# A change to a kernel

A Trainium2 kernel in raw Bass. Each change is traced through the code before it is run; then its result is given, and at the end why.

## The kernel

This version passes the check below. Parts that the changes do not touch are left out, as marked.

~~~python
from contextlib import ExitStack
import concourse.bass as bass
from concourse import mybir
ALU = mybir.AluOpType
AXIS = mybir.AxisListType
ACT = mybir.ActivationFunctionType
F32 = mybir.dt.float32
BF16 = mybir.dt.bfloat16
F16 = mybir.dt.float16
I32 = mybir.dt.int32
P = 128
TABLES = 0
QUAD = 4
LOAD_TILES = 5
# ... lines 15 to 53 stand in the diff
    E, F = edge.shape
    DEG = z_in.shape[0]
    KZ = DEG // P
    FULL = E // P
    REST = E - FULL * P
    NT = FULL + (REST > 0)
    NQ = -(-NT // QUAD)
    NW = N // NODE_P
    SW = SORT_WINDOWS
    LOC = NODE_P
    ROW, SUM, KEY = F + 2, F + 1, F + 1
    NTP = NQ * QUAD
    NLOAD = FULL // LOAD_TILES
    assert N == NW * NODE_P and NODE_P <= P and NW <= P and F == P and NW == SW
# ... lines 68 to 73 stand in the diff
    edges_in = [(quad0[s + 1] - quad0[s]) * QUAD * P if s + 1 < NS else E - quad0[s] * QUAD * P for s in range(NS)]
# ... lines 75 to 86 stand in the diff
        return sum(1 for c in range(min(n, FULL)) if c // LOAD_TILES % EDGE_SLOTS == slot)
    key_chunks = [(0, 0, HEAD), (0, HEAD, NTP // 2), (0, NTP // 2, NT), (1, 0, NTP // 2), (1, NTP // 2, NT)]
    KEYS = len(key_chunks)
    SRC_KEYS = 3
    assert HEAD >= SEGMENT_QUADS[0] * QUAD
    side = [[] for _ in range(NQ)]
    LAG = INDEX_RING + 2
# ... lines 94 to 103 stand in the diff
    def put(q, item):
        side[q].append(item)
# ... lines 106 to 111 stand in the diff
        put(quad0[1] + i - SRC_KEYS, ("keys", i, 0))
    for s in range(1, NS):
        put(quad0[s] - 4, ("starts", s, 0))
        put(quad0[s] - 3, ("lists", s, 0))
    backlog = [0.0, 0.0, 0.0]
    for q in range(2, NQ):
# ... lines 118 to 120 left out
        left = [x for x in todo["totals"] if x[0] == s + 1]
        if left and q >= quad0[s] + 1:
            for _ in range(min(-(-len(left) // max(1, quad0[s + 1] - 5 - q)), len(left))):
# ... lines 124 to 158 stand in the diff
        hot_dh = sb("hot_dh", [P, COUNT_RING, 2, LOC, 2], BF16)
        hot_dl = sb("hot_dl", [P, COUNT_RING, 2, NW, 2], BF16)
        dst_parts = sb("dst_parts", [P, 2, NTP], BF16)
        gate = sb("gate", [P, 2, 2 * D])
        normed = sb("normed", [P, 2, D])
        hot_w = sb("hot_w", [P, HOT_RING, 2, SW, 2], BF16)
        hot_t = sb("hot_t", [P, COUNT_RING, 2, SW, 2], BF16)
        ident = sb("ident", [P, P])
# ... lines 167 to 183 left out
        lists = sb("lists", [P, 5, SW])
        n_int = sb("n_int", [P, 2, SW], I32)
        cols = sb("cols", [P, 2])
        row_f = counts[:, 0:CMAX]
# ... lines 188 to 198 stand in the diff
        w_sb = sb("w_sb", [P, D])
        stats = sb("stats", [P, 2, 6])
        meanvar = sb("meanvar", [P, NW, 2])
# ... lines 202 to 208 stand in the diff
        ps_rank = bank[0][:, 0:SW * QUAD]
        ps_total = bank[1]
        ps_piece = [bank[2], bank[3], bank[5]]
        iota_ps = bank[4][:, 0:LOC]
        ps_in_count = bank[6][0:LOC, 0:NW]
        ps_sumT = bank[0:2]
        ps_y = bank[6:8]
# ... lines 216 to 218 left out
        s_fill_out = sem("s_fill_out")
        s_edge = [sem(f"s_edge{i}") for i in range(EDGE_SLOTS)]
        s_edge_last = sem("s_edge_last")
        s_x = [sem(f"s_x{i}") for i in range(NW // X_WINDOWS)]
# ... lines 223 to 233 stand in the diff
        s_chain = sem("s_chain")
        s_hot_t = sem("s_hot_t")
        s_snap = sem("s_snap")
        s_sumT = sem("s_sumT")
# ... lines 238 to 246 left out
        s_lists = sem("s_lists")
# ... lines 248 to 250 left out
        s_based = sem("s_based")
        s_index = sem("s_index")
# ... lines 253 to 259 stand in the diff
        s_var = sem("s_var")
        s_root = sem("s_root")
# ... lines 262 to 268 stand in the diff
        s_node = sem("s_node")
        s_y = sem("s_y")
        s_added = sem("s_added")
        def by_partition(ap):
            return ap.rearrange("(p w) d -> p w d", w=NW)
        def wait_scattered(eng, n):
            for slot in range(EDGE_SLOTS):
                if scattered(slot, n):
# ... lines 277 to 311 stand in the diff
            sp.dma_start(src_i[:, 0:FULL], src[0:FULL * P].rearrange("(p t) -> p t", p=P)).then_inc(s_src_in, 16)
            def load_edges(g):
                if g >= EDGE_SLOTS:
                    sp.wait_ge(s_scatter[g % EDGE_SLOTS], 16 * LOAD_TILES * (g // EDGE_SLOTS))
                sp.dma_start(edge_ring[:, g % EDGE_SLOTS, :, 0:F],
                             edge[0:FULL * P, :].rearrange("(p t) f -> p t f", p=P)[
                                 :, g * LOAD_TILES:(g + 1) * LOAD_TILES, :]).then_inc(s_edge[g % EDGE_SLOTS], 16)
# ... lines 319 to 323 left out
            sp.dma_start(edge_last[0:REST, 0:F], edge[FULL * P:E, :]).then_inc(s_edge_last, 16)
            for s in range(NS):
                sp.dma_start(area[s][edges_in[s]:edges_in[s] + rows_in[s], :].rearrange("(p k) f -> p (k f)", p=P),
                             fill[:, 0:ROW_GROUPS[s] * ROW]).then_inc(s_fill_out, 16)
            for k, v in enumerate((cent, vor)):
                sp.dma_start(vec_cols[0:NODE_P, k, :], v.rearrange("(p w) o -> p (w o)", w=NW)).then_inc(s_const_in, 16)
            for k, v in enumerate((w_cent, w_vor, b_cent, b_vor, b_sum)):
# ... lines 331 to 363 stand in the diff
            g.iota(pid[:, :], pattern=[[0, 1]], base=0, channel_multiplier=1,
                   allow_small_or_imprecise_dtypes=True).then_inc(s_made, 1)
            g.iota(iota_n[:, :], pattern=[[1, P]], base=0, channel_multiplier=0,
# ... lines 367 to 371 left out
            for q in range(NQ):
                pool.wait_ge(s_index, q + 1)
                for t in tiles(q):
                    c = q * QUAD + t
                    index = pos_i[:, q % INDEX_RING, t:t + 1]
                    rows = area[segment_of(q)][:, :]
                    if c < FULL:
                        load, slot, at = c // LOAD_TILES, c // LOAD_TILES % EDGE_SLOTS, c % LOAD_TILES
                        if at == 0:
                            pool.wait_ge(s_row_key, load + 1)
                        g.indirect_dma_start(rows, bass.IndirectOffsetOnAxis(index, 0), edge_ring[:, slot, at, :],
                                             None).then_inc(s_scatter[slot], 16)
                    else:
# ... lines 385 to 404 stand in the diff
            chained = [0]
            def mark(ins):
                chained[0] += 1
                ins.then_inc(s_chain, 1)
                return chained[0]
            def need(count):
                dve.wait_ge(s_chain, count)
            def link(ins):
                need(mark(ins))
# ... lines 414 to 483 left out
            def make_lists(s):
# ... lines 485 to 494 left out
                link(v.tensor_tensor_scan(ends, ones_f[:, 0:1].to_broadcast([P, SW]), many, 0.0, ALU.mult, ALU.add))
                link(v.tensor_tensor(begins, ends, many, ALU.subtract))
# ... lines 497 to 504 stand in the diff
                v.tensor_scalar(step[0:SW, 0:C], iota_c[0:SW, 0:C], cols[0:SW, 0:1], None, ALU.is_ge).then_inc(s_step, 1)
                dve.wait_ge(s_first_row, s + 1)
# ... lines 507 to 519 stand in the diff
                if c == 0:
                    dve.wait_ge(s_lists, s + 1)
                dve.wait_ge(s_piece_in[n % PIECE_SLOTS], 16 * (n // PIECE_SLOTS + 1))
                if n >= HOT_SLOTS:
                    dve.wait_ge(s_piece, n - HOT_SLOTS + 1)
                G = ROW_GROUPS[s]
                v.scalar_tensor_tensor(out=hot_n[:, n % HOT_SLOTS, 0:G, :],
                                       in0=iota_ps.unsqueeze(1).to_broadcast([P, G, LOC]),
                                       scalar=wkey[:, s % 2, c:c + 1],
                                       in1=piece_ring[:, n % PIECE_SLOTS, 0:G, KEY:ROW].to_broadcast([P, G, LOC]),
                                       op0=ALU.add, op1=ALU.is_equal).then_inc(s_hot_n, 1)
                if c >= FOLD_LAG:
                    fold(s, c - FOLD_LAG)
# ... lines 533 to 552 stand in the diff
                    dve.wait_ge(s_count, h - COUNT_RING + 1)
                hot_tiles(hot_dl[:, b, :, :, :], dst_parts[:, 1, :], h, NW)
                hot_tiles(hot_dh[:, b, :, :, :], dst_parts[:, 0, :], h, LOC).then_inc(s_hot, 1)
            def indegrees():
                dve.wait_ge(s_count, NQ)
                v.tensor_scalar(deg_i[0:LOC, :], ps_in_count, DEG - 1.0, None, ALU.min).then_inc(s_in_deg, 1)
            def stat(w):
                if w % X_WINDOWS == 0:
# ... lines 561 to 576 stand in the diff
                if w >= 2:
# ... lines 578 to 584 stand in the diff
                last.then_inc(s_pre, 1)
# ... lines 586 to 622 stand in the diff
                hot_tiles(hot_w[:, q % HOT_RING, :, :, :], src_w, q, SW).then_inc(s_hot_w, 1)
            def index(q):
                dve.wait_ge(s_pos, q + 1)
                if q >= INDEX_RING:
                    c0 = (q - INDEX_RING) * QUAD
                    for load in sorted({c // LOAD_TILES for c in range(c0, c0 + QUAD)}):
                        dve.wait_ge(s_scatter[load % EDGE_SLOTS], 16 * LOAD_TILES * (load // EDGE_SLOTS + 1))
                v.tensor_copy(pos_i[:, q % INDEX_RING, :], pos_f[:, q % 4, :]).then_inc(s_index, 1)
# ... lines 631 to 637 left out
            for q in range(NQ):
                if q + 1 < NQ:
                    hot_rows(q + 1)
                for what, s, i in side[q] + (after if q == NQ - 1 else []):
# ... lines 642 to 649 left out
                    elif what == "hist":
                        hist(s)
# ... lines 652 to 674 stand in the diff
            act.wait_ge(s_cleared, 1)
            act.dma_start(src_i[0:REST, FULL:NT], src[FULL * P:E].rearrange("(p t) -> p t", t=1)).then_inc(s_src_in, 16)
            act.dma_start(dst_i[0:REST, FULL:NT], dst[FULL * P:E].rearrange("(p t) -> p t", t=1)).then_inc(s_dst_in, 16)
            def positions(q):
# ... lines 679 to 682 left out
                part = ps_rank.rearrange("p (g w t) -> p g w t", g=2, t=2)
                for t in range(QUAD):
                    last = a.activation(junk[:, t, :], part[:, t // 2, :, t % 2], ACT.Relu, bias=mark_col[:, :],
                                        accum_out=pos_f[:, q % 4, t:t + 1])
                last.then_inc(s_pos, 1)
            def row_keys(g):
                act.wait_ge(s_keys, 1 if (g + 1) * LOAD_TILES <= HEAD else SRC_KEYS)
# ... lines 690 to 712 stand in the diff
                positions(q)
                for g in range(2, NLOAD):
                    if max(0, -(-g * LOAD_TILES // QUAD) - 1) == q:
                        row_keys(g)
                if q == NQ - 2:
                    act.wait_ge(s_edge_last, 16)
# ... lines 719 to 750 stand in the diff
            def add_totals(h, hot):
                s = segment_of(h)
                if h == quad0[s] and s > 0:
                    pe.wait_ge(s_lists, s)
# ... lines 755 to 783 left out
            def rebase(q):
# ... lines 785 to 787 left out
                t_.matmul(ps_rank, unmark_b[:, :], hot, start=False, stop=True, skip_group_check=True).then_inc(s_based, 1)
            def piece(s, c):
# ... lines 790 to 817 stand in the diff
                pe.wait_ge(s_hot, h + 1)
                for t in tiles(h):
                    last = t_.matmul(ps_in_count, hot_dh[:, b, t // 2, :, t % 2], hot_dl[:, b, t // 2, :, t % 2],
                                     start=(h == 0 and t == 0), stop=(h == NQ - 1 and t == len(tiles(h)) - 1))
                last.then_inc(s_count, 1)
            for h in range(quad0[1]):
                totals(h)
            for q in range(NQ):
                rank(q)
                for what, s, i in side[q] + (after if q == NQ - 1 else []):
# ... lines 828 to 831 left out
                    elif what == "hist":
                        count(s)
# ... lines 834 to 847 stand in the diff
    import numpy as _np
    import concourse.bacc as _bacc
# ... lines 850 to 866 left out
~~~

## The check

Each version is built for the chip and then run in the instruction-level simulator with its race detector on. The run must end, and the outputs must be finite and agree with the reference within bounds. A version can fail by a data race, a semaphore race, a deadlock, NaN or inf, wrong values, a read of memory that it has not written, or a refusal by the build. The simulator fills memory that was never written with NaN and refuses most reads of bytes that still belong to an earlier tile.

## Change 1, to the kernel above

~~~diff
--- before.py
+++ after.py
@@ -15,39 +15,44 @@
 EDGE_SLOTS = 6
 NODE_P = 125
 WIDE_P = 112
-STORE_WINDOWS = 6
+STORE_WINDOWS = 5
 X_WINDOWS = 5
 HEAD = 100
 EPS = 1e-5
-SEGMENT_QUADS = (25, 175, 130, 86)
+SEGMENT_QUADS = (25, 185, 125, 81)
 ROW_GROUPS = (2, 2, 2, 2)
 SORT_WINDOWS = 100
 PIECE_SLOTS = 11
 HOT_SLOTS = 6
-STAGE = 2
-STAGES = 6
-AHEAD = 10
-TABLE_SLOTS = 6
+PIECE_AHEAD = 3
+ROWS_LOADED = 4
+GROUPS_LOADED = 8
 FOLD_LAG = 2
 PIECE_BANKS = 3
-GATHERS = 6
-Z_GROUP = 10
-INDEX_RING = 12
+GATHERS = 15
+INDEX_RING = 8
 HOT_RING = 3
 COUNT_RING = 3
 LOAD_AHEAD = 4
+ROW_SLOTS = 55
+REST_STORE = 6
+REST_LOAD = 10
 MARK = 2.0 ** 18
-LOAD_LAG = 10
-COUNT_LAG = LOAD_LAG + 4
-SUM_LAG = COUNT_LAG
-PRODUCT_LAG = SUM_LAG + 2
-ADD_LAG = PRODUCT_LAG + 2
-BUDGET = 5.0
+COUNT_LAG = 3
+TURN_LAG = 4
+PRODUCT_LAG = 5
+BIAS_LAG = 5
+ADD_LAG = 7
+Z_LAG = 9
+BACK = 35
+BACK_LAG = 5
+COUNTED = 2
+BUDGET = 5.1
 BACKLOG = 2.0
-BASE = (0.55, 1.2, 2.5)
+BASE = (0.7, 1.4, 2.5)
 COST = {"keys": (8.0, 0.0, 0.0), "totals": (0.36, 0.4, 0.0), "starts": (2.0, 0.0, 0.0), "lists": (8.0, 2.0, 0.0),
-        "hist": (0.8, 0.8, 0.0), "stats": (0.62, 0.0, 0.0), "degrees": (2.0, 0.0, 0.0), "indegrees": (0.3, 0.0, 0.0),
-        "node": (2.3, 0.0, 1.3), "piece2": (0.83, 0.75, 0.3)}
+        "hist": (0.65, 1.1, 0.0), "stats": (0.62, 0.0, 0.0), "degrees": (2.0, 0.0, 0.0), "indegrees": (0.3, 0.0, 0.0),
+        "clear": (3.5, 0.0, 0.0), "node": (2.3, 0.0, 1.3), "piece2": (0.78, 0.75, 0.0)}
 def gnn_kernel(nc, x, src, dst, edge, cent, vor, z_in, z_out, w_cent, b_cent, w_vor, b_vor, w_sum, b_sum,
                tables, out):
     N, D = x.shape
@@ -68,6 +73,16 @@
     assert NT % QUAD == 1 and REST > 0 and FULL % LOAD_TILES == 0 and DEG % P == 0
     assert NW % X_WINDOWS == 0 and DEG <= 2048 and sum(SEGMENT_QUADS) == NQ and SW * QUAD <= 512
     NS = len(SEGMENT_QUADS)
+    CLEARS = 4
+    GUESTS = NW - ROW_SLOTS
+    assert GUESTS <= ROW_SLOTS and GUESTS % X_WINDOWS == 0 and ROW_SLOTS % X_WINDOWS == 0 and X_WINDOWS == STORE_WINDOWS
+    batches = ((0, GUESTS), (GUESTS, NW))
+    REST_PARTS = GUESTS // X_WINDOWS
+    X_ORDER = list(range(ROW_SLOTS // X_WINDOWS, NW // X_WINDOWS)) + list(range(REST_PARTS, ROW_SLOTS // X_WINDOWS)) + list(
+        range(REST_PARTS))
+    order = [i * X_WINDOWS + w for i in X_ORDER for w in range(X_WINDOWS)]
+    x_quad = [SEGMENT_QUADS[0] + 4 + 2 * j if i >= REST_PARTS else NQ for j, i in enumerate(X_ORDER)]
+    out_quad = [0] * REST_PARTS
     quad0 = [sum(SEGMENT_QUADS[:s]) for s in range(NS + 1)]
     def segment_of(q):
         return max(s for s in range(NS) if quad0[s] <= q)
@@ -75,12 +90,11 @@
     assert max(edges_in) + P < MARK and all(q * QUAD % LOAD_TILES == 0 for q in quad0[:NS])
     rows_in = [P * g for g in ROW_GROUPS]
     GMAX = max(ROW_GROUPS)
-    pieces = [-(-(edges_in[s] // rows_in[s] + SW) // STAGE) * STAGE for s in range(NS)]
+    pieces = [edges_in[s] // rows_in[s] + SW for s in range(NS)]
     piece0 = [sum(pieces[:s]) for s in range(NS + 1)]
     CMAX = max(pieces)
     assert CMAX <= 512
     area = [nc.dram_tensor(f"sorted{s}", (edges_in[s] + rows_in[s], ROW), F32).ap() for s in range(NS)]
-    sums = nc.dram_tensor("sums", (NODE_P, piece0[NS], SUM), F32).ap()
     def tiles(q):
         return range(min(QUAD, NT - q * QUAD))
     def scattered(slot, n):
@@ -94,10 +108,11 @@
     todo = {"totals": [(segment_of(h), ("totals", h, 0)) for h in range(quad0[1], NQ)],
             "piece": [(s, ("piece", s, c)) for s in range(NS - 1) for c in range(pieces[s])],
             "hist": [(0, ("hist", n, 0)) for n in range(NQ)] + [(0, ("indegrees", 0, 0))],
-            "node": [(0, ("degrees", 0, 0))] + [(0, ("node", w, 0)) for w in range(NW + 1)],
-            "stats": [(0, ("stats", w, 0)) for w in range(NW)]}
+            "node": [x for b, (j0, j1) in enumerate(batches) for x in [(0, ("degrees", b, 0))]
+                     + [(0, ("node", j, (j > j0) + 2 * (j < j1))) for j in range(j0, j1 + 1)]],
+            "stats": [(0, ("stats", j, 0)) for j in range(NW)]}
     KEYS1 = quad0[1] + KEYS - SRC_KEYS
-    STATS0 = quad0[1] + 50
+    STATS0 = quad0[1] + 40
     backlog = [0.0, 0.0, 0.0]
     def cost(item):
         return COST[f"piece{ROW_GROUPS[item[1]]}" if item[0] == "piece" else item[0]]
@@ -106,6 +121,8 @@
         for e in range(3):
             backlog[e] += cost(item)[e]
     put(0, ("lists", 0, 0))
+    for i in range(CLEARS):
+        put(2 + 2 * i, ("clear", i, 0))
     for i in range(1, SRC_KEYS):
         put(i - 1, ("keys", i, 0))
     for i in range(SRC_KEYS, KEYS):
@@ -124,35 +141,52 @@
                 put(q, todo["totals"].pop(0)[1])
         left = [x for x in todo["piece"] if x[0] < s]
         if q >= quad0[s] + LAG and left:
-            for _ in range(min(-(-len(left) // max(1, quad0[s + 1] - 4 - q)), len(left))):
+            for _ in range(min(-(-len(left) // max(1, quad0[s + 1] - 3 - q)), len(left))):
                 put(q, todo["piece"].pop(0)[1])
-        if q >= STATS0 and todo["stats"]:
-            put(q, todo["stats"].pop(0)[1])
+        for _ in range(2):
+            j = NW - len(todo["stats"])
+            if j < NW and q >= (STATS0 if j < GUESTS else max(x_quad[j // X_WINDOWS], STATS0) + 12):
+                put(q, todo["stats"].pop(0)[1])
         for line in ("node", "hist"):
-            while q >= KEYS1 and todo[line] and not (line == "node" and todo["stats"]):
-                item = todo[line][0][1]
-                kind = item[0]
+            while q >= KEYS1 and todo[line]:
+                kind, b, part = todo[line][0][1]
+                if kind == "degrees" and NW - len(todo["stats"]) < (GUESTS, NW)[b]:
+                    break
                 if max(backlog[e] + min(COST[kind][e], BUDGET) for e in range(3)) > BUDGET + BACKLOG:
                     break
                 put(q, todo[line].pop(0)[1])
+                if kind == "node" and part % 2 and b % X_WINDOWS == 0 and b <= GUESTS:
+                    out_quad[b // X_WINDOWS - 1] = q + REST_STORE
+                    x_quad[X_ORDER.index(b // X_WINDOWS - 1)] = q + REST_LOAD
                 if kind in ("node", "degrees"):
                     break
     assert not todo["totals"] and not todo["stats"]
     after = [x[1] for kind in ("piece", "hist", "node") for x in todo[kind]]
+    side_ahead = [side[q] for q in range(PIECE_AHEAD, NQ)]
+    side_ahead = [sum(side[0:PIECE_AHEAD + 1], [])] + side_ahead[1:] + [after] + [[] for _ in range(PIECE_AHEAD - 1)]
+    assert len(side_ahead) == NQ
+    ahead = pieces[NS - 1] - SW
+    tail_adds = sorted([(4 + w * (ahead + 10) // ROW_SLOTS if w < ROW_SLOTS else ahead + w - BACK_LAG, "z_in", w)
+                        for w in range(NW)]
+                       + [(ahead + BIAS_LAG + w, "bias", w) for w in range(NW)]
+                       + [(ahead + ADD_LAG + w, "product", w) for w in range(NW)]
+                       + [(ahead + Z_LAG + w, "z_out", w) for w in range(NW)])
+    added = {(kind, w): n + 1 for n, (_, kind, w) in enumerate(tail_adds)}
+    z_order = [(kind, w) for _, kind, w in tail_adds if kind in ("z_in", "z_out")]
     store_start = list(range(0, SW, STORE_WINDOWS)) + [SW]
     with ExitStack() as ctx:
         def sb(name, shape, dt=F32):
             return ctx.enter_context(nc.sbuf_tensor(name, shape, dt))
         def sem(name):
             return ctx.enter_context(nc.semaphore(name))
-        base = sb("base", [P, NW, D])
+        base = sb("base", [P, ROW_SLOTS, D])
+        acc = sb("acc", [P, SW, SUM])
+        assert 6 * NTP <= ROW_SLOTS * D
         work = base[:, :, :].rearrange("p a b -> p (a b)")
         src_i = work[:, 0:NT].bitcast(I32)
         dst_i = work[:, NTP:NTP + NT].bitcast(I32)
         edge_ring = sb("edge_ring", [P, EDGE_SLOTS, LOAD_TILES, ROW])
-        table_ring = edge_ring[:, :, :, :].rearrange("p a b f -> p (a b f)")[:, 0:TABLE_SLOTS * NS * SUM].rearrange(
-            "p (a s n) -> p a s n", s=NS, n=SUM)
-        assert TABLE_SLOTS * NS * SUM <= EDGE_SLOTS * LOAD_TILES * ROW
+        z_rows = edge_ring[:, :, :, :].rearrange("p a b f -> p (a b f)")[:, 0:GATHERS * D].rearrange("p (a n) -> p a n", n=D)
         edge_last = sb("edge_last", [P, ROW])
         key_f = sb("key_f", [P, NTP])
         src_w = sb("src_w", [P, NTP], BF16)
@@ -188,11 +222,8 @@
         step = upto[:, 0:CMAX]
         row_i = sb("row_i", [P, CMAX], I32)
         wkey = sb("wkey", [P, 2, CMAX])
-        same = sb("same", [P, 2, CMAX])
-        last_i = sb("last_i", [P, SW, NS], I32)
         piece_ring = sb("piece_ring", [P, PIECE_SLOTS, GMAX, ROW])
         hot_n = sb("hot_n", [P, HOT_SLOTS, GMAX, LOC])
-        stage = sb("stage", [P, STAGES, STAGE, SUM])
         sumT = sb("sumT", [P, 2, LOC])
         vec_cols = sb("vec_cols", [P, 2, NW])
         rows_b = sb("rows_b", [P, 5, D])
@@ -202,7 +233,6 @@
         rstd = sb("rstd", [P, 3, NW])
         shift = sb("shift", [P, NW])
         deg_i = sb("deg_i", [P, NW], I32)
-        out_count = sb("out_count", [P, NW])
         out_i = sb("out_i", [P, NW], I32)
         fill = piece_ring[:, 0, :, :].rearrange("p k f -> p (k f)")
         bank = [ctx.enter_context(nc.psum_tensor(f"bank{i}", [P, 512], F32)) for i in range(8)]
@@ -223,11 +253,10 @@
         s_scatter = [sem(f"s_scatter{i}") for i in range(EDGE_SLOTS)]
         s_scatter_last = sem("s_scatter_last")
         s_piece_in = [sem(f"s_piece_in{i}") for i in range(PIECE_SLOTS)]
-        s_sum_out = [sem(f"s_sum_out{i}") for i in range(STAGES)]
-        s_table_in = [sem(f"s_table_in{i}") for i in range(TABLE_SLOTS)]
-        s_z_in = [sem(f"s_z_in{i}") for i in range(NW // Z_GROUP)]
-        s_z_out = [sem(f"s_z_out{i}") for i in range(GATHERS)]
-        s_out = sem("s_out")
+        s_z_row = [sem(f"s_z_row{i}") for i in range(GATHERS)]
+        s_out = [sem(f"s_out{i}") for i in range(NW // STORE_WINDOWS)]
+        s_guest_out = [sem(f"s_guest_out{i}") for i in range(REST_PARTS)]
+        s_guest_in = [sem(f"s_guest_in{i}") for i in range(REST_PARTS)]
         s_made = sem("s_made")
         s_cleared = sem("s_cleared")
         s_keys = sem("s_keys")
@@ -253,7 +282,7 @@
         s_row_key = sem("s_row_key")
         s_hot_n = sem("s_hot_n")
         s_piece = sem("s_piece")
-        s_staged = sem("s_staged")
+        s_summed = sem("s_summed")
         s_hot = sem("s_hot")
         s_count = sem("s_count")
         s_mean = sem("s_mean")
@@ -262,7 +291,6 @@
         s_deg = sem("s_deg")
         s_in_deg = sem("s_in_deg")
         s_out_deg = sem("s_out_deg")
-        s_bias = sem("s_bias")
         s_pre = sem("s_pre")
         s_norm = sem("s_norm")
         s_gate = sem("s_gate")
@@ -277,35 +305,29 @@
                     eng.wait_ge(s_scatter[slot], 16 * scattered(slot, n))
             if n > FULL:
                 eng.wait_ge(s_scatter_last, 16)
-        def wait_sums(eng, n):
-            stores = -(-n // STAGE)
-            for b in range(STAGES):
-                if (stores + STAGES - 1 - b) // STAGES:
-                    eng.wait_ge(s_sum_out[b], 16 * ((stores + STAGES - 1 - b) // STAGES))
-        def load_tables(eng, w, segments):
-            if w == 0:
-                wait_scattered(eng, NT)
-            if w >= TABLE_SLOTS:
-                eng.wait_ge(s_sumT, w - TABLE_SLOTS + 1)
-                eng.wait_ge(s_out_deg, w - TABLE_SLOTS + 1)
-            wait_sums(eng, piece0[NS - 1] + edges_in[NS - 1] // rows_in[NS - 1] + w + 1)
-            for s in segments:
-                at = eng.value_load(last_i[0:1, w, s:s + 1], min_val=0, max_val=piece0[NS] - 1)
-                eng.dma_start(table_ring[0:NODE_P, w % TABLE_SLOTS, s, :],
-                              sums[:, bass.ds(at, 1), :].rearrange("p o f -> p (o f)")
-                              ).then_inc(s_table_in[w % TABLE_SLOTS], 16)
-        def load_piece(eng, s, c):
-            n = piece0[s] + c
-            if c == 0 or s == NS - 1 and c == 1:
-                eng.wait_ge(s_fill_out, 16 * NS)
-                wait_scattered(eng, min(quad0[s + 1] * QUAD, NT))
-                eng.wait_ge(s_lists, s + 1)
-            if n >= PIECE_SLOTS:
-                eng.wait_ge(s_piece, n - PIECE_SLOTS + 1)
-            row = eng.value_load(row_i[32 * (s % 2):32 * (s % 2) + 1, c:c + 1], min_val=0, max_val=edges_in[s])
-            eng.dma_start(piece_ring[:, n % PIECE_SLOTS, 0:ROW_GROUPS[s], :].rearrange("p k f -> p (k f)"),
-                         area[s][bass.ds(row, rows_in[s]), :].rearrange("(p k) f -> p (k f)", k=ROW_GROUPS[s])
-                         ).then_inc(s_piece_in[n % PIECE_SLOTS], 16)
+        def loaded(engine, ap, top):
+            return nc.values_load_multi_w_load_instructions(
+                ap, engines=[engine], min_val=0, max_val=top,
+                skip_runtime_bounds_check_because="the lists hold numbers that are clamped to this range when they are made")[1]
+        class Rows:
+            def __init__(self, eng, engine, s):
+                self.eng, self.engine, self.s, self.values = eng, engine, s, []
+            def load(self, c):
+                eng, s = self.eng, self.s
+                n = piece0[s] + c
+                if c == 0:
+                    eng.wait_ge(s_fill_out, 16 * NS)
+                    wait_scattered(eng, min(quad0[s + 1] * QUAD, NT))
+                    eng.wait_ge(s_lists, s + 1)
+                if c % ROWS_LOADED == 0:
+                    self.values = loaded(self.engine, row_i[32 * (s % 2):32 * (s % 2) + 1,
+                                                            c:min(c + ROWS_LOADED, pieces[s])], edges_in[s])
+                if n >= PIECE_SLOTS:
+                    eng.wait_ge(s_piece, n - PIECE_SLOTS + 1)
+                row = self.values[c % ROWS_LOADED]
+                eng.dma_start(piece_ring[:, n % PIECE_SLOTS, 0:ROW_GROUPS[s], :].rearrange("p k f -> p (k f)"),
+                              area[s][bass.ds(row, rows_in[s]), :].rearrange("(p k) f -> p (k f)", k=ROW_GROUPS[s])
+                              ).then_inc(s_piece_in[n % PIECE_SLOTS], 16)
         block = ctx.enter_context(nc.Block())
         @block.sync
         def _(sp):
@@ -331,33 +353,49 @@
                 row = v if k < 2 else v.rearrange("(o d) -> o d", o=1)
                 sp.dma_start(rows_b[:, k, :], row[0].partition_broadcast(P)).then_inc(s_const_in, 16)
             sp.dma_start(w_sb[:, :], w_sum).then_inc(s_const_in, 16)
-            def x_windows(i):
+            def x_windows(j):
+                i = X_ORDER[j]
                 w0, w1 = i * X_WINDOWS, (i + 1) * X_WINDOWS
+                at = w0 % ROW_SLOTS
+                if i < REST_PARTS:
+                    sp.wait_ge(s_guest_out[i], 32)
                 for p0, p1 in ((0, WIDE_P), (WIDE_P, NODE_P)):
-                    sp.dma_start(base[p0:p1, w0:w1, :], by_partition(x)[p0:p1, w0:w1, :]).then_inc(s_x[i], 16)
-            X0 = quad0[1] + 4
+                    sp.dma_start(base[p0:p1, at:at + X_WINDOWS, :], by_partition(x)[p0:p1, w0:w1, :]).then_inc(s_x[j], 16)
+            def guests_out(i):
+                w0 = ROW_SLOTS + i * X_WINDOWS
+                sp.wait_ge(s_node, (i + 1) * X_WINDOWS)
+                for p0, p1 in ((0, WIDE_P), (WIDE_P, NODE_P)):
+                    sp.dma_start(by_partition(out)[p0:p1, w0:w0 + X_WINDOWS, :],
+                                 base[p0:p1, i * X_WINDOWS:(i + 1) * X_WINDOWS, :]).then_inc(s_guest_out[i], 16)
+            def guests_in(i):
+                w0 = ROW_SLOTS + i * X_WINDOWS
+                sp.wait_ge(s_out[i], 32)
+                for p0, p1 in ((0, WIDE_P), (WIDE_P, NODE_P)):
+                    sp.dma_start(base[p0:p1, i * X_WINDOWS:(i + 1) * X_WINDOWS, :],
+                                 by_partition(out)[p0:p1, w0:w0 + X_WINDOWS, :]).then_inc(s_guest_in[i], 16)
+            rows = [Rows(sp, mybir.EngineType.SP, s) for s in range(NS)]
             for q in range(NQ):
                 for g in range(EDGE_SLOTS, NLOAD):
                     if -(-(g - EDGE_SLOTS + 1) * LOAD_TILES // QUAD) + LOAD_AHEAD == q:
                         load_edges(g)
-                if X0 <= q < X0 + 2 * len(s_x) and (q - X0) % 2 == 0:
-                    if q == X0:
-                        sp.wait_ge(s_keys, KEYS)
-                    x_windows((q - X0) // 2)
-                for what, s, i in side[q] + (after if q == NQ - 1 else []):
+                if q == x_quad[0]:
+                    sp.wait_ge(s_keys, KEYS)
+                for j, at in enumerate(x_quad):
+                    if at == q:
+                        x_windows(j)
+                for i, at in enumerate(out_quad):
+                    if at == q:
+                        guests_out(i)
+                for what, s, i in side_ahead[q]:
                     if what == "piece":
-                        load_piece(sp, s, i)
-            ahead = pieces[NS - 1] - SW
-            for c in range(pieces[NS - 1] + LOAD_LAG):
-                if c < pieces[NS - 1] and c % 2 == 0:
-                    load_piece(sp, NS - 1, c)
-                if c >= ahead + LOAD_LAG:
-                    load_tables(sp, c - ahead - LOAD_LAG, range(NS // 2))
-            for w0, w1 in zip(store_start, store_start[1:]):
-                sp.wait_ge(s_added, w1)
-                for p0, p1 in ((0, WIDE_P), (WIDE_P, NODE_P)):
-                    sp.dma_start(by_partition(out)[p0:p1, w0:w1, :], base[p0:p1, w0:w1, :]).then_inc(s_out, 16)
-            sp.wait_ge(s_out, 16 * 2 * (len(store_start) - 1))
+                        rows[s].load(i)
+            for c in range(pieces[NS - 1]):
+                rows[NS - 1].load(c)
+                i, left = divmod(c - ahead - BACK, X_WINDOWS)
+                if left == 0 and 0 <= i < REST_PARTS:
+                    guests_in(i)
+            for stored in s_out:
+                sp.wait_ge(stored, 32)
         @block.gpsimd
         def _(pool):
             g = nc.gpsimd
@@ -385,20 +423,17 @@
                         pool.wait_ge(s_row_key, NLOAD + 1)
                         g.indirect_dma_start(rows, bass.IndirectOffsetOnAxis(index[0:REST, :], 0),
                                              edge_last[0:REST, :], None).then_inc(s_scatter_last, 16)
-            def gather(w, table, index, done):
-                g.indirect_dma_start(base[0:NODE_P, w, :], None, table[:, :],
-                                     bass.IndirectOffsetOnAxis(index[0:NODE_P, w:w + 1], 0),
-                                     compute_op=ALU.add).then_inc(done, 16)
-            pool.wait_ge(s_node, NW)
             pool.wait_ge(s_in_deg, 1)
-            for w in range(NW):
-                gather(w, z_in, deg_i, s_z_in[w // Z_GROUP])
-            for w in range(NW):
-                pool.wait_ge(s_out_deg, w + 1)
-                pool.wait_ge(s_bias, w + 1)
-                if w >= GATHERS:
-                    pool.wait_ge(s_added, w - GATHERS + 1)
-                gather(w, z_out, out_i, s_z_out[w % GATHERS])
+            wait_scattered(pool, NT)
+            for n, (kind, w) in enumerate(z_order):
+                table, index = {"z_in": (z_in, deg_i), "z_out": (z_out, out_i)}[kind]
+                if kind == "z_out":
+                    pool.wait_ge(s_out_deg, w // COUNTED + 1)
+                if n >= GATHERS:
+                    pool.wait_ge(s_added, added[z_order[n - GATHERS]])
+                g.indirect_dma_start(z_rows[0:NODE_P, n % GATHERS, :], None, table[:, :],
+                                     bass.IndirectOffsetOnAxis(index[0:NODE_P, w:w + 1], 0)
+                                     ).then_inc(s_z_row[n % GATHERS], 16)
         @block.vector
         def _(dve):
             v = nc.vector
@@ -497,8 +532,6 @@
                 link(v.scalar_tensor_tensor(out=origin, in0=begins, scalar=-float(rows_in[s]), in1=first,
                                             op0=ALU.mult, op1=ALU.add))
                 v.tensor_copy(change[:, 0:1], origin[:, 0:1])
-                v.tensor_scalar(last_i[:, 0:SW - 1, s], ends[:, 0:SW - 1], piece0[s] - 1.0, None, ALU.add)
-                v.memset(last_i[:, SW - 1:SW, s], piece0[s] + C - 1)
                 v.tensor_tensor(change[:, 1:SW], origin[:, 1:SW], origin[:, 0:SW - 1], ALU.subtract).then_inc(s_list_row, 1)
                 dve.wait_ge(s_list_col, s + 1)
                 link(v.tensor_copy(cols[0:SW, :], ps_total[0:SW, 0:2]))
@@ -507,13 +540,12 @@
                 link(v.scalar_tensor_tensor(out=row_f[:, 0:C], in0=iota_c[:, 0:C], scalar=float(rows_in[s]),
                                             in1=ps_total[:, 0:C], op0=ALU.mult, op1=ALU.add))
                 if s >= 2:
-                    dve.wait_ge(s_staged, piece0[s - 1])
+                    dve.wait_ge(s_summed, piece0[s - 1])
                 at = slice(32 * b, 32 * b + 1)
                 v.tensor_scalar(row_i[at, 0:C], row_f[at, 0:C], float(edges_in[s]), None, ALU.min).then_inc(s_first_taken, 1)
                 dve.wait_ge(s_window_of, s + 1)
-                v.memset(same[:, b, 0:1], 0.0)
-                link(v.tensor_scalar(wkey[:, b, 0:C], ps_total[:, 0:C], -1.0, 256.0, ALU.add, ALU.mult))
-                v.tensor_tensor(same[:, b, 1:C], wkey[:, b, 1:C], wkey[:, b, 0:C - 1], ALU.is_equal).then_inc(s_lists, 1)
+                v.tensor_scalar(row_i[64 + 32 * b:65 + 32 * b, 0:C], ps_total[64 + 32 * b:65 + 32 * b, 0:C], -1.0, None, ALU.add)
+                v.tensor_scalar(wkey[:, b, 0:C], ps_total[:, 0:C], -1.0, 256.0, ALU.add, ALU.mult).then_inc(s_lists, 1)
                 dve.wait_ge(s_lists, s + 1)
             def piece(s, c):
                 n = piece0[s] + c
@@ -533,20 +565,23 @@
                 if c == pieces[s] - 1:
                     for k in range(FOLD_LAG):
                         fold(s, c - FOLD_LAG + 1 + k)
+            groups = []
             def fold(s, c):
                 n = piece0[s] + c
-                b = n // STAGE % STAGES
-                if n % STAGE == 0 and n >= STAGES * STAGE:
-                    dve.wait_ge(s_sum_out[b], 16 * (n // STAGE // STAGES))
+                if c % GROUPS_LOADED == 0:
+                    groups[:] = loaded(mybir.EngineType.DVE, row_i[64 + 32 * (s % 2):65 + 32 * (s % 2),
+                                                                   c:min(c + GROUPS_LOADED, pieces[s])], SW - 1)
                 dve.wait_ge(s_piece, n + 1)
-                to, new = stage[0:LOC, b, n % STAGE, :], ps_piece[n % PIECE_BANKS][0:LOC, 0:SUM]
-                if c == 0:
-                    v.tensor_copy(to, new).then_inc(s_staged, 1)
+                if n == 0:
+                    need(cleared[0])
                 else:
-                    dve.wait_ge(s_staged, n)
-                    v.scalar_tensor_tensor(out=to, in0=stage[0:LOC, (n - 1) // STAGE % STAGES, (n - 1) % STAGE, :],
-                                           scalar=same[0:LOC, s % 2, c:c + 1], in1=new,
-                                           op0=ALU.mult, op1=ALU.add).then_inc(s_staged, 1)
+                    dve.wait_ge(s_summed, n)
+                to = acc[0:LOC, bass.ds(groups[c % GROUPS_LOADED], 1), :].rearrange("p o f -> p (o f)")
+                v.tensor_tensor(to, ps_piece[n % PIECE_BANKS][0:LOC, 0:SUM], to, ALU.add).then_inc(s_summed, 1)
+            cleared = [0]
+            def clear(i):
+                n = SW // CLEARS
+                cleared[0] = mark(v.memset(acc[:, i * n:(i + 1) * n, :], 0.0))
             def hist(h):
                 b = h % COUNT_RING
                 if h >= COUNT_RING:
@@ -561,16 +596,19 @@
                     dve.wait_ge(s_x[w // X_WINDOWS], 32)
                 if w >= 2:
                     dve.wait_ge(s_mean, w - 1)
-                link(v.bn_stats(stats[0:NODE_P, w % 2, :], base[0:NODE_P, w, :]))
+                link(v.bn_stats(stats[0:NODE_P, w % 2, :], base[0:NODE_P, order[w] % ROW_SLOTS, :]))
                 v.bn_aggr(meanvar[0:NODE_P, w, :], stats[0:NODE_P, w % 2, :]).then_inc(s_mean, 1)
-                if w == NW - 1:
-                    dve.wait_ge(s_mean, NW)
-                    v.tensor_scalar(rstd[0:NODE_P, 0, :], meanvar[0:NODE_P, :, 1], EPS, None, ALU.add).then_inc(s_var, 1)
-            def degrees():
-                dve.wait_ge(s_root, 1)
-                link(v.reciprocal(rstd[0:NODE_P, 2, :], rstd[0:NODE_P, 1, :]))
-                v.scalar_tensor_tensor(out=shift[0:NODE_P, :], in0=meanvar[0:NODE_P, :, 0], scalar=-1.0,
-                                       in1=rstd[0:NODE_P, 2, :], op0=ALU.mult, op1=ALU.mult).then_inc(s_deg, 1)
+                if w + 1 in (GUESTS, NW):
+                    w0 = 0 if w < GUESTS else GUESTS
+                    dve.wait_ge(s_mean, w + 1)
+                    v.tensor_scalar(rstd[0:NODE_P, 0, w0:w + 1], meanvar[0:NODE_P, w0:w + 1, 1], EPS, None,
+                                    ALU.add).then_inc(s_var, 1)
+            def degrees(b):
+                ws = slice(*batches[b])
+                dve.wait_ge(s_root, b + 1)
+                link(v.reciprocal(rstd[0:NODE_P, 2, ws], rstd[0:NODE_P, 1, ws]))
+                v.scalar_tensor_tensor(out=shift[0:NODE_P, ws], in0=meanvar[0:NODE_P, ws, 0], scalar=-1.0,
+                                       in1=rstd[0:NODE_P, 2, ws], op0=ALU.mult, op1=ALU.mult).then_inc(s_deg, 1)
                 dve.wait_ge(s_const_in, 16 * 8)
             def node_args(w):
                 b = w % 2
@@ -578,7 +616,7 @@
                     dve.wait_ge(s_node, w - 1)
                 for k in range(2):
                     last = v.scalar_tensor_tensor(out=gate[0:NODE_P, b, k * D:(k + 1) * D], in0=rows_b[0:NODE_P, k, :],
-                                                  scalar=vec_cols[0:NODE_P, k, w:w + 1], in1=rows_b[0:NODE_P, 2 + k, :],
+                                                  scalar=vec_cols[0:NODE_P, k, order[w]:order[w] + 1], in1=rows_b[0:NODE_P, 2 + k, :],
                                                   op0=ALU.mult, op1=ALU.add)
                     if k == 0:
                         yield
@@ -586,37 +624,45 @@
                 yield
             def node_sum(w):
                 b = w % 2
-                acc = base[0:NODE_P, w, :]
+                row = base[0:NODE_P, order[w] % ROW_SLOTS, :]
                 dve.wait_ge(s_norm, w + 1)
-                m = mark(v.tensor_tensor(acc, acc, normed[0:NODE_P, b, :], ALU.add))
+                m = mark(v.tensor_tensor(row, row, normed[0:NODE_P, b, :], ALU.add))
                 dve.wait_ge(s_gate, w + 1)
                 yield
                 need(m)
-                m = mark(v.tensor_tensor(acc, acc, gate[0:NODE_P, b, 0:D], ALU.add))
+                m = mark(v.tensor_tensor(row, row, gate[0:NODE_P, b, 0:D], ALU.add))
                 yield
                 need(m)
-                v.tensor_tensor(acc, acc, gate[0:NODE_P, b, D:2 * D], ALU.add).then_inc(s_node, 1)
+                v.tensor_tensor(row, row, gate[0:NODE_P, b, D:2 * D], ALU.add).then_inc(s_node, 1)
                 yield
-            def node(w):
-                works = ([node_args(w)] if w < NW else []) + ([node_sum(w - 1)] if w > 0 else [])
+            def node(w, parts):
+                works = ([node_args(w)] if parts >= 2 else []) + ([node_sum(w - 1)] if parts % 2 else [])
                 while works:
                     works = [x for x in works if next(x, "done") != "done"]
-            def count_out(w):
-                dve.wait_ge(s_table_in[w % TABLE_SLOTS], 16 * NS * (w // TABLE_SLOTS + 1))
-                link(v.tensor_reduce(out_count[0:NODE_P, w:w + 1], table_ring[0:NODE_P, w % TABLE_SLOTS, :, F],
-                                     AXIS.X, ALU.add))
-                v.tensor_scalar(out_i[0:NODE_P, w:w + 1], out_count[0:NODE_P, w:w + 1], DEG - 1.0, None,
+            def count_out(i):
+                w0, w1 = i * COUNTED, (i + 1) * COUNTED
+                dve.wait_ge(s_summed, piece0[NS - 1] + ahead + w1)
+                v.tensor_scalar(out_i[0:NODE_P, w0:w1], acc[0:NODE_P, w0:w1, F], DEG - 1.0, None,
                                 ALU.min).then_inc(s_out_deg, 1)
-                if w % Z_GROUP == 0:
-                    dve.wait_ge(s_z_in[w // Z_GROUP], 16 * Z_GROUP)
-                acc = base[0:NODE_P, w, :]
-                v.scalar_tensor_tensor(out=acc, in0=rows_b[0:NODE_P, 4, :], scalar=out_count[0:NODE_P, w:w + 1], in1=acc,
-                                       op0=ALU.mult, op1=ALU.add).then_inc(s_bias, 1)
-            def add_product(w):
-                dve.wait_ge(s_y, w + 1)
-                dve.wait_ge(s_z_out[w % GATHERS], 16 * (w // GATHERS + 1))
-                v.tensor_tensor(base[0:NODE_P, w, :], ps_y[w % 2][0:NODE_P, 0:D], base[0:NODE_P, w, :],
-                                ALU.add).then_inc(s_added, 1)
+            def add_to_row(kind, w):
+                row = base[0:NODE_P, w % ROW_SLOTS, :]
+                if w >= ROW_SLOTS:
+                    dve.wait_ge(s_guest_in[(w - ROW_SLOTS) // X_WINDOWS], 32)
+                before = [added[kind_, w] for kind_ in ("z_in", "bias", "product", "z_out") if added[kind_, w] < added[kind, w]]
+                if before:
+                    dve.wait_ge(s_added, max(before))
+                if kind == "bias":
+                    dve.wait_ge(s_summed, piece0[NS - 1] + ahead + w + 1)
+                    last = v.scalar_tensor_tensor(out=row, in0=rows_b[0:NODE_P, 4, :], scalar=acc[0:NODE_P, w, F:SUM], in1=row,
+                                                  op0=ALU.mult, op1=ALU.add)
+                elif kind == "product":
+                    dve.wait_ge(s_y, w + 1)
+                    last = v.tensor_tensor(row, ps_y[w % 2][0:NODE_P, 0:D], row, ALU.add)
+                else:
+                    n = z_order.index((kind, w))
+                    dve.wait_ge(s_z_row[n % GATHERS], 16 * (n // GATHERS + 1))
+                    last = v.tensor_tensor(row, z_rows[0:NODE_P, n % GATHERS, :], row, ALU.add)
+                last.then_inc(s_added, 1)
             def hot_rows(q):
                 if q >= HOT_RING:
                     dve.wait_ge(s_based, q - HOT_RING + 1)
@@ -652,23 +698,26 @@
                     elif what == "stats":
                         stat(s)
                     elif what == "degrees":
-                        degrees()
+                        degrees(s)
+                    elif what == "clear":
+                        clear(s)
                     elif what == "node":
-                        node(s)
+                        node(s, i)
                     elif what == "indegrees":
                         indegrees()
                     elif what == "piece":
                         piece(s, i)
                 index(q)
-            ahead = pieces[NS - 1] - SW
             dve.wait_ge(s_node, NW)
-            for c in range(pieces[NS - 1] + ADD_LAG):
+            for c in range(pieces[NS - 1] + Z_LAG):
                 if c < pieces[NS - 1]:
                     piece(NS - 1, c)
-                if ahead + COUNT_LAG <= c < pieces[NS - 1] + COUNT_LAG:
-                    count_out(c - ahead - COUNT_LAG)
-                if c >= ahead + ADD_LAG:
-                    add_product(c - ahead - ADD_LAG)
+                i, late = divmod(c - ahead - COUNT_LAG - COUNTED + 1, COUNTED)
+                if late == 0 and 0 <= i < NW // COUNTED:
+                    count_out(i)
+                for at, kind, w in tail_adds:
+                    if at == c:
+                        add_to_row(kind, w)
         @block.scalar
         def _(act):
             a = nc.scalar
@@ -690,23 +739,17 @@
                 act.wait_ge(s_edge[g % EDGE_SLOTS], 16 * (g // EDGE_SLOTS + 1))
                 a.activation(edge_ring[:, g % EDGE_SLOTS, :, KEY], key_f[:, g * LOAD_TILES:(g + 1) * LOAD_TILES],
                              ACT.Copy).then_inc(s_row_key, 1)
-            def store_sums(n):
-                n0 = n - n % STAGE
-                act.wait_ge(s_staged, n0 + STAGE)
-                b = n // STAGE % STAGES
-                act.dma_start(sums[:, n0:n0 + STAGE, :], stage[0:LOC, b, :, :]).then_inc(s_sum_out[b], 16)
-            def piece(s, c):
-                n = piece0[s] + c
-                if n % STAGE == 0 and c >= 2 * STAGE:
-                    store_sums(n - 2 * STAGE)
-                if c == pieces[s] - 1:
-                    store_sums(n - STAGE)
-                    store_sums(n)
             def copy_sum(n):
                 act.wait_ge(s_sumT, n + 1)
                 if n >= 2:
                     act.wait_ge(s_y, n - 1)
                 a.activation(sumT[:, n % 2, :], ps_sumT[n % 2][:, 0:LOC], ACT.Copy).then_inc(s_sumT_sb, 1)
+            def store(i):
+                w0, w1 = store_start[i:i + 2]
+                at = w0 % ROW_SLOTS
+                act.wait_ge(s_added, max(added["z_out", w] for w in range(w0, w1)))
+                for p0, p1 in ((0, WIDE_P), (WIDE_P, NODE_P)):
+                    act.dma_start(by_partition(out)[p0:p1, w0:w1, :], base[p0:p1, at:at + w1 - w0, :]).then_inc(s_out[i], 16)
             row_keys(0)
             row_keys(1)
             for q in range(NQ):
@@ -719,32 +762,27 @@
                     a.activation(edge_last[:, KEY:ROW], key_f[:, FULL:NT], ACT.Copy).then_inc(s_row_key, 1)
                 for what, s, i in side[q] + (after if q == NQ - 1 else []):
                     if what == "degrees":
-                        act.wait_ge(s_var, 1)
-                        a.activation(rstd[0:NODE_P, 1, :], rstd[0:NODE_P, 0, :], ACT.Sqrt).then_inc(s_root, 1)
-                    elif what == "node" and s < NW:
+                        ws = slice(*batches[s])
+                        act.wait_ge(s_var, s + 1)
+                        a.activation(rstd[0:NODE_P, 1, ws], rstd[0:NODE_P, 0, ws], ACT.Sqrt).then_inc(s_root, 1)
+                    elif what == "node" and i >= 2:
                         b, w = s % 2, s
-                        if s == 0:
-                            act.wait_ge(s_deg, 1)
+                        if s in (0, GUESTS):
+                            act.wait_ge(s_deg, 1 if s == 0 else 2)
                         if s >= 2:
                             act.wait_ge(s_node, s - 1)
-                        a.activation(normed[0:NODE_P, b, :], base[0:NODE_P, w, :], ACT.Relu, bias=shift[0:NODE_P, w:w + 1],
+                        a.activation(normed[0:NODE_P, b, :], base[0:NODE_P, order[w] % ROW_SLOTS, :], ACT.Relu, bias=shift[0:NODE_P, w:w + 1],
                                      scale=rstd[0:NODE_P, 2, w:w + 1]).then_inc(s_norm, 1)
                         act.wait_ge(s_pre, s + 1)
                         a.activation(gate[0:NODE_P, b, :], gate[0:NODE_P, b, :], ACT.Sigmoid).then_inc(s_gate, 1)
-                    elif what == "piece":
-                        piece(s, i)
-            ahead = pieces[NS - 1] - SW
-            for c in range(1, AHEAD, 2):
-                load_piece(act, NS - 1, c)
-            for c in range(pieces[NS - 1] + SUM_LAG + 1):
-                if c + AHEAD < pieces[NS - 1] and (c + AHEAD) % 2 == 1:
-                    load_piece(act, NS - 1, c + AHEAD)
-                if c < pieces[NS - 1]:
-                    piece(NS - 1, c)
-                if ahead + LOAD_LAG <= c < pieces[NS - 1] + LOAD_LAG:
-                    load_tables(act, c - ahead - LOAD_LAG, range(NS // 2, NS))
-                if c >= ahead + SUM_LAG + 1:
-                    copy_sum(c - ahead - SUM_LAG - 1)
+            for w in range(NW):
+                copy_sum(w)
+                stored = w - (Z_LAG - TURN_LAG + 1)
+                if stored in store_start[1:]:
+                    store(store_start.index(stored) - 1)
+            for i in range(len(store_start) - 1):
+                if store_start[i + 1] > NW - 1 - (Z_LAG - TURN_LAG + 1):
+                    store(i)
         @block.tensor
         def _(pe):
             t_ = nc.tensor
@@ -790,28 +828,24 @@
                 n = piece0[s] + c
                 pe.wait_ge(s_hot_n, n + 1)
                 if n >= PIECE_BANKS:
-                    pe.wait_ge(s_staged, n - PIECE_BANKS + 1)
+                    pe.wait_ge(s_summed, n - PIECE_BANKS + 1)
                 to = ps_piece[n % PIECE_BANKS][0:LOC, 0:SUM]
                 for k in range(ROW_GROUPS[s]):
                     last = t_.matmul(to, hot_n[:, n % HOT_SLOTS, k, :], piece_ring[:, n % PIECE_SLOTS, k, 0:SUM], start=(k == 0),
                                      stop=(k == ROW_GROUPS[s] - 1))
                 last.then_inc(s_piece, 1)
-            def add_tables(w):
-                if w == 0:
-                    pe.wait_ge(s_lists, NS)
+            def turn(w):
+                pe.wait_ge(s_summed, piece0[NS - 1] + ahead + w + 1)
                 if w >= 2:
                     pe.wait_ge(s_sumT_sb, w - 1)
-                pe.wait_ge(s_table_in[w % TABLE_SLOTS], 16 * NS * (w // TABLE_SLOTS + 1))
-                for k in range(NS):
-                    last = t_.matmul(ps_sumT[w % 2][:, 0:LOC], table_ring[0:NODE_P, w % TABLE_SLOTS, k, 0:F],
-                                     ident[0:NODE_P, 0:LOC], start=(k == 0), stop=(k == NS - 1))
-                last.then_inc(s_sumT, 1)
+                t_.matmul(ps_sumT[w % 2][:, 0:LOC], acc[0:NODE_P, w, 0:F], ident[0:NODE_P, 0:LOC],
+                          start=True, stop=True).then_inc(s_sumT, 1)
             def product(n):
                 if n == 0:
                     pe.wait_ge(s_in_deg, 1)
                 pe.wait_ge(s_sumT_sb, n + 1)
                 if n >= 2:
-                    pe.wait_ge(s_added, n - 1)
+                    pe.wait_ge(s_added, added["product", n - 2])
                 t_.matmul(ps_y[n % 2][0:NODE_P, 0:D], sumT[:, n % 2, :], w_sb[:, :], start=True, stop=True).then_inc(s_y, 1)
             def count(h):
                 b = h % COUNT_RING
@@ -834,14 +868,13 @@
                     elif what == "piece":
                         piece(s, i)
                 rebase(q)
-            ahead = pieces[NS - 1] - SW
             for c in range(pieces[NS - 1] + PRODUCT_LAG):
                 if c < pieces[NS - 1]:
                     piece(NS - 1, c)
                 if c >= ahead + PRODUCT_LAG:
                     product(c - ahead - PRODUCT_LAG)
-                if ahead + SUM_LAG <= c < pieces[NS - 1] + SUM_LAG:
-                    add_tables(c - ahead - SUM_LAG)
+                if ahead + TURN_LAG <= c < pieces[NS - 1] + TURN_LAG:
+                    turn(c - ahead - TURN_LAG)
 _INS = ['x', 'src', 'dst', 'edge_attr_128', 'node_vec1', 'node_vec1_n2', 'L0_gnn_z_in', 'L0_gnn_z_out',
         'L0_gnn_W_cent', 'L0_gnn_b_cent', 'L0_gnn_W_vor', 'L0_gnn_b_vor', 'L0_gnn_W_sum', 'L0_gnn_b_sum']
 def kernel(**inputs):
~~~

### Trace

1. Hunks in order.
   - Constants: `STORE_WINDOWS` 5, `SEGMENT_QUADS` (25, 185, 125, 81), `INDEX_RING` 8, `GATHERS` 15, `ROW_SLOTS` 55, and new lags.
   - Window order: `GUESTS`, `X_ORDER`, `order`, `x_quad`, `out_quad`. The DRAM `sums` goes.
   - Side schedule: "clear" items, two node batches, `side_ahead`, `tail_adds`, `added`, `z_order`.
   - SBUF: `base` shrinks to 55 rows. `acc` is new. `z_rows` aliases `edge_ring`. `same`, `last_i`, `stage`, `out_count` go.
   - Semaphores: `s_z_row`, per-store `s_out`, `s_guest_out`, `s_guest_in`, `s_summed` replace the staging ones.
   - SP: class `Rows`, `guests_out`, `guests_in`. Pool: plain gathers. DVE: `fold` into `acc` at a register index, `clear`, batched stats, `add_to_row`. ACT: `store`. PE: `turn`.

2. Build-time numbers. The quads sum to 416, so `NTP` = 1664 and `NT` = 1661. Segment starts are tiles 100, 840 and 1340, all multiples of 5. `edges_in[1]` = 94720, so `pieces[1]` = 370 + 100 = 470 ≤ 512. Does `assert 6 * NTP <= ROW_SLOTS * D` hold? 9984 needs D ≥ 182. D is not F, since `w_sb` is [P, D] and only F is tied to P. The shape of x is not printed. With D = 256 the bound is 14080, and `z_rows` takes 15·256 = 3840 of the 3900 ring elements, which fits closely. D = 256 is the consistent reading.

3. Space. With D = 256, `base` goes from 102400 to 56320 bytes per partition and `acc` adds 51600, a net +5520. `stage` returns 6192, `same` 3600, `last_i` 1600 and `out_count` 400. `CMAX` growth of 20 columns costs a few hundred bytes. The printed changes net a reduction. Semaphores grow by a little over 20; the visible names stay well under the 256 that the Trainium skill's overview gives.

4. `acc` before first read. `clear` runs at q = 2, 4, 6, 8 and covers 4·25 = 100 windows on all partitions. `fold` at n = 0 does `need(cleared[0])`; pieces begin at q = 35, so the count is the last clear's. Later folds wait `s_summed, n`, so each read-modify-write sees its predecessor. The operands are one PSUM and one SBUF input, legal for VectorE.

5. Window numbers. `row_i[64 + 32 * b...]` is written from `ps_total - 1` after `s_window_of`, just before `wkey`, whose increment is `s_lists`; DVE then waits `s_lists, s + 1`. Could list s = 2 overwrite numbers still needed? It waits `s_summed, piece0[s - 1]`, by which all folds of segment 0 have used their registers. All its pieces are placed by q = 206 and lists(2) runs at 207, so this wait can be met.

6. SP row loads. `side_ahead` has NQ − 3 entries, plus `after`, plus two empties, giving NQ. SP at q loads pieces for quad q + 3. Can the 11 slots lock it? With 6 pieces a quad (350 over 68), the last load for q + 3 needs a piece no later than the first of q + 2. ACT `row_keys` at q' needs an edge load that SP issues by q' − 1, and ACT does `positions(q')` first. DVE therefore reaches side[q + 2] while SP sits at q. Node work at q + 1 needs ACT through `row_keys` of q + 1, whose load SP has issued. No cycle appears.

7. Index ring of 8. `index(q)` waits for whole loads covering quad q − 8; the furthest tile is about 4q − 25, a quad already indexed. `LAG` is 10, so pieces follow the scatters.

8. Guests leaving. `X_ORDER` is 11..19, 9..10, 0..8. Positions 0..44 hold windows 55..99 in slots 0..44, positions 45..54 hold their own windows, and 55..99 hold windows 0..44. After node b = 5, 10, ..., 45 with an odd part, `out_quad[b//5 - 1]` = q + 6 and the matching `x_quad` = q + 10. `guests_out` waits `s_node` (i+1)·5. The reload waits `s_guest_out[i], 32`, two DMAs of 16 each. An unset entry would keep `x_quad` at NQ and trip the stats assert, not pass silently.

9. Batches. node(45) occurs first as part 1 (sum of 44), then as part 2 after degrees(1). `s_var`, `s_root` and `s_deg` reach 1, then 2; the columns are 0:45 and 45:100. `vec_cols` and base use `order[w]`, while `rstd` and `shift` use the position, matching `meanvar`.

10. Tail timing. Remaining tiles give `ahead` = 160 or slightly over. count_out(i) runs at c = ahead + 4 + 2i and needs ahead + 2i + 2 sums; fold lag 2 has made ahead + 2i + 3. The last is c = ahead + 102, inside ahead + 109. Bias w needs ahead + w + 1, at c = ahead + 5 + w. `turn(w)` uses the same bound as the old table load, and the later folds belong to later windows.

11. PE and DVE. `product(n)` at ahead + 5 + n waits for product n − 2, which DVE adds at that same c. DVE needs piece(c), which PE issued first, and before product it has only bias w = n, since "product" sorts before "z_in" and "z_out". It closes. Banks 0 and 1: removed `pe.wait_ge(s_lists, NS)` is implied by `s_summed` of the last segment, whose folds follow lists(3); scatter completion implies the rank reads ended. Bank 6 keeps its `s_in_deg` wait.

12. Guests returning. `guests_in(0)` follows SP load ahead + 35 and waits `s_out[0], 32`. ACT stores windows 0..4 after copy_sum(11), needing turn(11) at ahead + 15 and z_out 4 at ahead + 13. Loads up to ahead + 35 are issued by then, so it is met. z_in 55 comes at ahead + 50 and waits `s_guest_in[0]`. For i = 8: SP at ahead + 75, store after turn(51) at ahead + 55, use at ahead + 90. The remaining stores are 18 and 19; the loop covers 0..17.

13. Gathers. `z_rows` overwrites `edge_ring`: `wait_scattered(pool, NT)` precedes. Does any `s_z_row` slot hold two gathers in flight? Gather n waits `s_added` past the add of gather n − 15, which itself waited for the full 16. The DMA page of the Trainium skill demands exactly that separation per slot. The z_out index waits `s_out_deg, w // 2 + 1`, and the count comes at a c no later than any add behind it.

14. Left out: PE and DVE dispatch lines, `lists` internals and the register builder's behaviour. On the printed lines no fault is met. The riskiest new access is the guest reload into `base` slots, closed by `sp.wait_ge(s_out[i], 32)` and `dve.wait_ge(s_guest_in[...], 32)`. A pass is forecast.

Verdict before the run: it passes the check (chance of passing: 81 in 100).

### Result

The version passed the check. It also gave the right result on a Trainium2 chip.

## Why change 1 passed

A near version deadlocked:

~~~text
DeadlockException: Deadlock detected!
simulate(): machine quiescent with 8 timeline(s) still parked — deadlock:
  Core 0: DVE waits for SP, SP waits for PL, PL waits for DVE.
  Core 0: DVE is stuck at I-20405 (EventSemaphore, just before kernel.py:598): s_x11 (Sem122) is 0 and must be >= 32. SP I-986 (DMACopy, kernel.py:362) would add 16, but comes 64 instructions after I-784, where SP is stuck; 1 more instruction would add to it.
  Core 0: SP is stuck at I-784 (DMACopy, kernel.py:337): s_scatter1 (Sem132) is 1008 and must be >= 1040. PL I-12300 (DMACopy, kernel.py:419) would add 16, but comes 1 instruction after I-12299, where PL is stuck; 216 more instructions would add to it.
[cut]
~~~

From that version to this one (the hunks that bear on the fault; one other is left out):

~~~diff
--- before.py
+++ after.py
@@ -77,9 +77,10 @@
     GUESTS = NW - ROW_SLOTS
     assert GUESTS <= ROW_SLOTS and GUESTS % X_WINDOWS == 0 and ROW_SLOTS % X_WINDOWS == 0 and X_WINDOWS == STORE_WINDOWS
+    batches = ((0, GUESTS), (GUESTS, NW))
     REST_PARTS = GUESTS // X_WINDOWS
     X_ORDER = list(range(ROW_SLOTS // X_WINDOWS, NW // X_WINDOWS)) + list(range(REST_PARTS, ROW_SLOTS // X_WINDOWS)) + list(
         range(REST_PARTS))
     order = [i * X_WINDOWS + w for i in X_ORDER for w in range(X_WINDOWS)]
-    x_quad = [SEGMENT_QUADS[0] + 4 + 2 * i for i in range(NW // X_WINDOWS)]
+    x_quad = [SEGMENT_QUADS[0] + 4 + 2 * j if i >= REST_PARTS else NQ for j, i in enumerate(X_ORDER)]
     out_quad = [0] * REST_PARTS
     quad0 = [sum(SEGMENT_QUADS[:s]) for s in range(NS + 1)]
@@ -108,6 +109,6 @@
             "piece": [(s, ("piece", s, c)) for s in range(NS - 1) for c in range(pieces[s])],
             "hist": [(0, ("hist", n, 0)) for n in range(NQ)] + [(0, ("indegrees", 0, 0))],
-            "node": [(0, ("degrees", 0, 0))] + [(0, ("node", j, 0)) for j in range(GUESTS)]
-            + [(0, ("degrees", 1, 0))] + [(0, ("node", j, 0)) for j in range(GUESTS, NW + 1)],
+            "node": [x for b, (j0, j1) in enumerate(batches) for x in [(0, ("degrees", b, 0))]
+                     + [(0, ("node", j, (j > j0) + 2 * (j < j1))) for j in range(j0, j1 + 1)]],
             "stats": [(0, ("stats", j, 0)) for j in range(NW)]}
     KEYS1 = quad0[1] + KEYS - SRC_KEYS
@@ -149,5 +150,5 @@
         for line in ("node", "hist"):
             while q >= KEYS1 and todo[line]:
-                kind, b = todo[line][0][1][0:2]
+                kind, b, part = todo[line][0][1]
                 if kind == "degrees" and NW - len(todo["stats"]) < (GUESTS, NW)[b]:
                     break
@@ -155,5 +156,5 @@
                     break
                 put(q, todo[line].pop(0)[1])
-                if kind == "node" and b and b % X_WINDOWS == 0 and b <= GUESTS:
+                if kind == "node" and part % 2 and b % X_WINDOWS == 0 and b <= GUESTS:
                     out_quad[b // X_WINDOWS - 1] = q + REST_STORE
                     x_quad[X_ORDER.index(b // X_WINDOWS - 1)] = q + REST_LOAD
@@ -635,6 +636,6 @@
                 v.tensor_tensor(row, row, gate[0:NODE_P, b, D:2 * D], ALU.add).then_inc(s_node, 1)
                 yield
-            def node(w):
-                works = ([node_args(w)] if w < NW else []) + ([node_sum(w - 1)] if w > 0 else [])
+            def node(w, parts):
+                works = ([node_args(w)] if parts >= 2 else []) + ([node_sum(w - 1)] if parts % 2 else [])
                 while works:
                     works = [x for x in works if next(x, "done") != "done"]
@@ -702,5 +703,5 @@
                         clear(s)
                     elif what == "node":
-                        node(s)
+                        node(s, i)
                     elif what == "indegrees":
                         indegrees()
@@ -762,8 +763,8 @@
                 for what, s, i in side[q] + (after if q == NQ - 1 else []):
                     if what == "degrees":
-                        ws = slice(*((0, GUESTS), (GUESTS, NW))[s])
+                        ws = slice(*batches[s])
                         act.wait_ge(s_var, s + 1)
                         a.activation(rstd[0:NODE_P, 1, ws], rstd[0:NODE_P, 0, ws], ACT.Sqrt).then_inc(s_root, 1)
-                    elif what == "node" and s < NW:
+                    elif what == "node" and i >= 2:
                         b, w = s % 2, s
                         if s in (0, GUESTS):
~~~

The delicate place is a DVE `stat` placed before the quad in which SP issues its x load. SP works in program order, and its edge loads need scatters that wait for DVE's `index`.

In the near version `x_quad` gave every group a default, 51 for j = 11. Stats run two per quad from `STATS0` = 65, so stat 55 went to quad 92. Node 5 is placed at quad 93 at the earliest, and only then was `x_quad[11]` moved, to 103 or later.

The message fits. `s_x11` is 0. SP stands at `s_scatter1` ≥ 1040, its quad-97 edge load (g = 79). 1008 is 63 scatters, so tile 368, in quad 92, is next, and likely waits for `index(92)`, which follows the stuck stat.

The passing line `if i >= REST_PARTS else NQ` withholds such stats until node placement sets `x_quad`, and `+ 12` then puts them after the load.

That alone would not suffice: `degrees` 1 waits for every stat to be placed, while group 19's quad is set only by node 45, which stood behind it. `batches` therefore places node 45 first as part 1 (finish row 44) and later as part 2; `node(w, parts)` and ACT's `i >= 2` follow. The rule comes from the code and the message.

The trace in hindsight. The forecast was right. Recounted, step 11 passes over `count_out`, which at odd n also stands before the product on DVE, but its sums are already made by then. The deciding risk was only partly covered: step 8 noted that an unset `x_quad` stays at NQ and would trip the stats assert, and step 9 that node 45 is split. Neither compared the quad of a stat with the quad of its load; step 6 checked SP, ACT and DVE for pieces, edge loads and node work alone, and step 14 named the guest reload as riskiest. Step 2's D = 256 is a guess, since the shape is not printed; step 14 lists the left-out dispatch lines and register builder. The result settles space, the register-indexed fold and those left-out lines for this run.

To carry over. When a build-time schedule fills in a load's slot later, check that consumers placed meanwhile cannot use the default, and that the item which sets it is not queued behind something waiting for those consumers.
